# A change to a kernel

A Trainium2 kernel in raw Bass. Each change is traced through the code before it is run; then its result is given, and at the end why.

## The inputs

The reference program's inputs, by name, type and shape:

~~~text
x: float32 [50000, 256]
src: int32 [12500]
dst: int32 [12500]
edge_attr_256: float32 [12500, 256]
L0_gnn_W1: float32 [256, 512]
L0_gnn_b1: float32 [512]
L0_gnn_bn_gamma: float32 [512]
L0_gnn_bn_beta: float32 [512]
L0_gnn_W2: float32 [512, 256]
L0_gnn_b2: float32 [256]
L0_gnn_ln_w: float32 [256]
L0_gnn_ln_b: float32 [256]
L0_gnn_gn_w: float32 [256]
L0_gnn_gn_b: float32 [256]
L0_gnn_gn_ms: float32 [256]
L1_gnn_W: float32 [256, 256]
L1_gnn_M: float32 [256, 256]
~~~

## The kernel

This version passes the check below. Parts that the changes do not touch are left out, as marked.

~~~python
# ... lines 1 to 7 stand in the diff
ALU = mybir.AluOpType
ACT = mybir.ActivationFunctionType
NODES, CH, HID, EDGES = 50000, 256, 512, 12500
P = 128
T = 3
TILES = NODES // P
GROUPS = TILES // T
REST = NODES - P * TILES
NG = GROUPS + 1
GC = P * T
TW = 4
WHOLE = TILES // TW
NW = WHOLE + 2
GW = P * TW
UW, RU = 24, 8
KC = CH // P
HC = HID // P
EP = P - 1
ET = -(-EDGES // EP)
EREST = EDGES - EP * (ET - 1)
# ... lines 28 to 33 stand in the diff
    k, u, r, n = at
    return k - lag, (u - lag) % n, r + (u - lag) // n, n
def ring(at, size):
    k, u, r, n = at
    assert n % size == 0
    return u % size, r * (n // size) + u // size
def is_int(k):
    return isinstance(k, int)
def inside(at, n):
    return not is_int(at[0]) or 0 <= at[0] < n
def after(eng, sem, count):
    if not is_int(count) or count > 0:
        eng.wait_ge(sem, count)
# ... lines 47 to 57 left out
def wide_shape(k):
    if not is_int(k) or k < WHOLE:
        return P, TW
    return (P, TILES - WHOLE * TW) if k == WHOLE else (REST, 1)
# ... lines 62 to 64 left out
def wide_rows(table, k):
    if is_int(k) and k == NW - 1:
        return table[P * TILES:NODES, :].rearrange("(p t) c -> p t c", t=1)
    n = wide_shape(k)[1]
# ... lines 69 to 81 stand in the diff
        step((k, k % unroll, k // unroll, unroll))
GU, EU = 8, 6
EH = EU // 2
AHEAD = 12
def mixed_rounds(eng, group, edge, group_flush, edge_flush):
    def one_round(i):
        for u in range(GU):
            group(back((i * GU + u, u, i, GU), -AHEAD))
            if u % 4 < 3:
                e = u // 4 * 3 + u % 4
                edge((i * EU + e, e, i, EU))
    full = NG // GU
# ... lines 94 to 101 left out
    for j in range(max(len(left), len(tiles))):
        for kind, k in left[j:j + 1] + tiles[j:j + 1]:
            if kind == "g":
                group((k, k % GU, k // GU, GU))
            else:
# ... lines 107 to 113 stand in the diff
    sorted_src = nc.dram_tensor("sorted_src", (ST * P, 1), I32, kind="Internal").ap()
# ... lines 115 to 127 stand in the diff
            phase.append(nc.alloc_semaphore(name))
            return phase[-1]
# ... lines 130 to 133 left out
        bank = [ctx.enter_context(nc.psum_tensor(f"bank{i}", [P, 512], FP32)) for i in range(2)]
        pair = [ctx.enter_context(nc.psum_tensor(f"pair{i}", [P, 2, 512], FP32)) for i in range(3)]
        ident = sb("ident", [P, P])
# ... lines 137 to 145 left out
        Ws = sb("Ws", [P, KC, CH])
# ... lines 147 to 150 left out
        unsorted = sb("unsorted", [1, 1], I32)
        index = sb("index", [P, ET, 4], I32)
# ... lines 153 to 158 stand in the diff
        bnA = sb("bnA", [P, HC])
# ... lines 160 to 165 stand in the diff
        b2v, lnwv, lnbv, gnwv, gnbv, gnmsv = (vec[:, 12 + 2 * i:14 + 2 * i] for i in range(6))
        def dst_columns(t):
            return dst_table[bass.ds(t * P, P)].rearrange("(a n) -> a n", a=1).broadcast_to([P, P])
# ... lines 169 to 171 left out
        consts = sem("consts")
        pool_consts = sem("pool_consts")
        ident_zero = sem("ident_zero")
# ... lines 175 to 180 stand in the diff
        idx_chain = sem("idx_chain")
# ... lines 182 to 209 left out
        ea_in = [sem(f"ea_in{s}") for s in range(EU)]
# ... lines 211 to 217 stand in the diff
        evar_done = sem("evar_done")
# ... lines 219 to 236 left out
        GH = 4
        with ExitStack() as scope, nc.Block() as block:
            zeros = sb("zeros", [P, 512], scope=scope)
            vec_rows = sb("vec_rows", [24, P], scope=scope)
            dst_f = sb("dst_f", [P, ET], scope=scope)
            last_of = sb("last_of", [P, ET], scope=scope)
# ... lines 243 to 248 stand in the diff
            next_rows = sb("next_rows", [ET, P], I32, scope=scope)
            rows_f = sb("rows_f", [ET, 3, P], scope=scope)
            src_f = sb("src_f", [P, ET], scope=scope)
# ... lines 252 to 271 left out
            hr = sb("hr", [P, GH, T, CA], scope=scope)
# ... lines 273 to 276 left out
            e_d = sb("e_d", [P, EU, CH], scope=scope)
# ... lines 278 to 284 left out
            idx = sb("idx", [P, EU, 4], I32, scope=scope)
# ... lines 286 to 292 left out
            def _(sp):
# ... lines 294 to 301 left out
                def edge(at):
# ... lines 303 to 315 left out
                    if inside(at, ET):
# ... lines 317 to 319 left out
                        sp.dma_start(sum_table[bass.ds(t * P, P), :], e_tot[:, s, 0:CH]).then_inc(sum_out[s], 16)
                group((0, 0, 0, GU))
                sp.wait_ge(pads, 1)
                full = EP * (ET - 1)
                for tile, table, shift in ((src_rows, src, 0), (dst_rows, dst, 0), (next_rows, dst, 1)):
                    sp.dma_start(tile[0:ET - 1, 1:P],
# ... lines 326 to 334 stand in the diff
                unsorted_sp = sp.value_load(unsorted[0:1, 0:1], min_val=0, max_val=1)
# ... lines 336 to 348 left out
                sp.dma_start(W1s[:], W1.rearrange("(k p) n -> p k n", p=P)).then_inc(split_loaded, 16)
# ... lines 350 to 360 stand in the diff
                             ).then_inc(ids_in, 16)
                sp.dma_start(ids[0:REST, (NW - 1) * TW:(NW - 1) * TW + 1], id_table[P * TILES:NODES, :]).then_inc(ids_in, 16)
# ... lines 363 to 366 left out
            def _(pool):
# ... lines 368 to 381 left out
                def edge(at):
# ... lines 383 to 387 left out
                    pool.indirect_dma_start(e_s[:, s, :], None, x[:, :],
                                            bass.IndirectOffsetOnAxis(ap=idx[:, s, 0:1], axis=0),
                                            bounds_check=NODES - 1, oob_is_err=False).then_inc(sd_in[s], 16)
# ... lines 391 to 394 left out
                    pool.indirect_dma_start(e_d[:, s, :], None, x[:, :],
                                            bass.IndirectOffsetOnAxis(ap=idx[:, s, 1:2], axis=0),
                                            bounds_check=NODES - 1, oob_is_err=False).then_inc(sd_in[s], 16)
                    if is_int(t) and t == 0:
                        pool.wait_ge(ids_clear, 32)
                    pool.indirect_dma_start(id_table[:, :],
# ... lines 401 to 406 stand in the diff
                                   pattern=[[-1, P]], channel_multiplier=1).then_inc(ident_made, 1)
                pool.iota(edge_id[:], [[P, ET]], base=0, channel_multiplier=1).then_inc(pool_consts, 1)
                pool.wait_ge(flag_made, 1)
                with pool.If(pool.value_load(unsorted[0:1, 0:1], min_val=0, max_val=1) > 0):
                    pool.iota(order_i[:], [[1, CW]], base=0, channel_multiplier=0).then_inc(pool_consts, 1)
                    pool.memset(edge_pairs[:], NO_ROW).then_inc(pairs_clear, 1)
                    pool.wait_ge(pairs_clear, 1)
                    full = P * (ST - 1)
# ... lines 415 to 535 left out
            def _(dve):
# ... lines 537 to 571 left out
                def edge(at):
# ... lines 573 to 625 left out
                    if inside(six, ET):
# ... lines 627 to 630 left out
                        dve.scalar_tensor_tensor(out=e_q[:, s, 0:CH + 1], in0=e_tot[:, s, 0:CH + 1],
                                                 scalar=once_last[:, bass.ds(t, 1)], in1=e_hd[:, s, 0:CH + 1], op0=ALU.mult,
# ... lines 633 to 640 stand in the diff
                dve.memset(zeros[:], 0.0).then_inc(consts, 1)
# ... lines 642 to 647 left out
                dve.reduce_max(falls[:, P:P + 1], falls[:, 1:P], axis=mybir.AxisListType.X).then_inc(falls_made, 1)
                dve.wait_ge(falls_turned, 1)
                dve.reduce_max(any_fall[:], pair[1][0:1, 1, 0:ET], axis=mybir.AxisListType.X).then_inc(falls_made, 1)
# ... lines 651 to 708 left out
                dve.tensor_scalar(key_tmp[:], last_of[:], -float(NO_ROW), float(NO_ROW), ALU.mult,
                                  ALU.add).then_inc(idx_chain, 1)
                dve.wait_ge(idx_chain, 4)
                dve.tensor_tensor(key_tmp[:], key_tmp[:], dst_f[:], ALU.add).then_inc(idx_chain, 1)
                dve.wait_ge(idx_chain, 5)
                dve.tensor_copy(index[:, :, 2], key_tmp[:])
                dve.wait_ge(pool_consts, 1)
# ... lines 716 to 721 stand in the diff
                                         op0=ALU.mult, op1=ALU.mult).then_inc(index_made, 1)
# ... lines 723 to 737 left out
            def _(pe):
# ... lines 739 to 781 left out
                pe.transpose(pair[1][0:1, 1, 0:ET], falls[:, P:P + 1], ident[0:ET, 0:ET]).then_inc(falls_turned, 1)
                pe.wait_ge(falls_made, 3)
                pe.wait_ge(rows_float, 1)
                for j in range(3):
                    pe.transpose(pair[1][:, 0, j * P:j * P + ET], rows_f[:, j, :], ident[0:ET, 0:ET])
                pe.matmul(pair[1][:, 1, 0:ET], rows_f[:, 1, P - 1:P].broadcast_to([ET, P]), ident[0:ET, 0:ET],
                          start=True, stop=True).then_inc(turned, 1)
# ... lines 789 to 794 stand in the diff
# ... lines 795 to 800 left out
        N = float(NODES)
        bn_ready = sem("bn_ready")
# ... lines 803 to 808 stand in the diff
        y_stays = sb("y_stays", [P, KEPT, KC, GW], scope=kept)
        def stays(k):
            return is_int(k) and k < KEPT
        x2_in = [sem(f"x2_in{s}") for s in range(NU)]
# ... lines 813 to 821 stand in the diff
        t2_made = sem("t2_made")
# ... lines 823 to 830 left out
        yst_done = sem("yst_done")
        hT_ps, z_ps, y_ps = pair[0], [pair[1][:, 0, :], pair[1][:, 1, :], pair[2][:, 0, :], pair[2][:, 1, :]], bank
        with ExitStack() as scope, nc.Block() as block:
            xr = sb("xr2", [P, NU, TW, CH], scope=scope)
            ar = sb("ar2", [P, AU, TW, CH], scope=scope)
            hr = sb("hr2", [P, AU, TW, CH], scope=scope)
# ... lines 837 to 842 left out
# ... lines 843 to 850 stand in the diff
                return y_stays[:, k, :, :] if stays(k) else yr[:, s, :, :]
            @block.sync
            def _(sp):
                def step(at):
                    if inside(at, NW):
                        k = at[0]
                        s, used = ring(at, NU)
                        p, n = wide_shape(k)
                        if is_int(k) and k < KEPT + NU:
                            after(sp, h2n_done, k - NU + 1)
                        else:
                            after(sp, xh_out[s], 16 * (used - KEPT // NU))
                        sp.dma_start(xbuf(k, s)[0:p, 0:n, :], wide_rows(x, k)).then_inc(x2_in[s], 16)
                    three = back(at, 3)
                    if inside(three, NW) and not stays(three[0]):
                        k = three[0]
                        s, _ = ring(three, NU)
                        p, n = wide_shape(k)
                        sp.wait_ge(xh2_done, k + 1)
                        sp.dma_start(wide_rows(xh_table, k), xr[0:p, s, 0:n, :]).then_inc(xh_out[s], 16)
                    six = back(at, 6)
                    if inside(six, NW) and not stays(six[0]):
                        k = six[0]
                        s, _ = ring(six, AU)
                        n = wide_columns(k)
# ... lines 876 to 921 stand in the diff
# ... lines 922 to 972 left out
                def step(at):
                    keep_y(back(at, 2))
                    keep_high(back(at, -1))
                    pieces = norm(back(at, -2))
                    for m in range(HC):
                        hidden(at, m)
                        for piece in (pieces[0:2], pieces[2:4], [], [])[m]:
                            piece()
# ... lines 981 to 995 left out
            def _(dve):
# ... lines 997 to 1017 left out
                def stats(at, c):
# ... lines 1019 to 1025 left out
                    one = dve.bn_stats(yst[:, c, bass.ds(k, 1), :].rearrange("p a b -> p (a b)"),
# ... lines 1027 to 1032 stand in the diff
                    k = at[0]
# ... lines 1034 to 1038 left out
                def low(at, m):
# ... lines 1040 to 1045 left out
                    dve.tensor_tensor(rL[:, s, m, 0:n], r32[:, m, 0:n], rH[:, s, m, 0:n].bitcast(FP32),
                                      ALU.subtract).then_inc(rl_kept, 1)
                def step(at):
                    stats(back(at, 2), 0)
                    keep_low(back(at, -1))
                    stats(back(at, 2), 1)
                    high(at, 0)
                    low(at, 0)
                    high(at, 1)
                    low(at, 1)
                    add(back(at, -2))
                    high(at, 2)
# ... lines 1058 to 1063 stand in the diff
                    ins.then_inc(c0, 1)
                    dve.wait_ge(c0, count[0])
# ... lines 1066 to 1088 left out
                link(dve.reciprocal(small[:, 6, :], small[:, 4, :]))
                link(dve.tensor_tensor(bnA[:], small[:, 6, :], gammav, ALU.mult))
# ... lines 1091 to 1097 stand in the diff
                    if not inside(at, NW):
# ... lines 1099 to 1108 left out
                    last.then_inc(t2_made, 1)
# ... lines 1110 to 1138 left out
                def step(at):
                    first = is_int(at[0]) and at[0] == 0
                    if not first:
                        turn(back(at, -1))
                    for m in range(HC):
                        hidden(at, m)
                        if first and m == 1:
                            turn(back(at, -1))
                        output(back(at, 1), m)
# ... lines 1148 to 1168 left out
        mu_in = sem("mu_in")
# ... lines 1170 to 1178 left out
        row = [small[:, i, 0:2] for i in range(16)]
# ... lines 1180 to 1182 left out
        def skipped(s):
# ... lines 1184 to 1190 stand in the diff
        g_done = sem("g_done")
        gt_made = sem("gt_made")
        x1_done = sem("x1_done")
# ... lines 1194 to 1203 left out
        early_in = sem("early_in")
# ... lines 1205 to 1211 left out
        with ExitStack() as scope, nc.Block() as block:
# ... lines 1213 to 1215 left out
            x1r = sb("x1r", [P, RU, TW, CH], scope=scope)
# ... lines 1217 to 1219 left out
            slot = sb("slot", [P, UW // RU, RU * TW], I32, scope=scope)
# ... lines 1221 to 1230 left out
            def _(sp):
                def load(at):
# ... lines 1233 to 1238 left out
                    if not (is_int(k) and k < RL):
                        sp.wait_ge(x1_done, k - RL + 1)
                        sp.wait_ge(g_done, k - RL + 1)
# ... lines 1242 to 1254 stand in the diff
                    late = back(at, 8)
                    if inside(late, NW):
                        k = late[0]
                        s, _ = ring(late, OL)
                        p, n = wide_shape(k)
                        sp.wait_ge(o_done, k + 1)
                        sp.dma_start(wide_rows(out, k), orr[0:p, s, 0:n, :]).then_inc(o_out[s], 16)
                for k in range(KEPT, RL):
# ... lines 1263 to 1269 stand in the diff
            @block.gpsimd
            def _(pool):
                def set_slots(r, part):
                    first = r * UW + part * RU
                    if is_int(r) and first >= NW:
                        return
# ... lines 1276 to 1282 stand in the diff
                    if u in (3, 11):
                        set_slots(r, u // RU + 1)
                    if u == 19:
                        set_slots(r + 1, 0)
                    if not inside(at, NW):
                        return
                    s, _ = ring(at, RU)
                    part = u // RU
                    p, n = wide_shape(k)
                    pool.wait_ge(slot_set, 3 * r + 1 + part)
# ... lines 1293 to 1311 stand in the diff
                def step(at):
# ... lines 1313 to 1363 left out
            def _(dve):
                def step(at):
                    one = back(at, 1)
                    if inside(one, NW):
                        k = one[0]
                        s, used = ring(one, RL)
                        b, bused = ring(one, RU)
                        p, n = wide_shape(k)
                        if not stays(k):
# ... lines 1373 to 1379 stand in the diff
                        dve.tensor_tensor(flat(x1r[:, b, :, :], p, n), flat(xh, p, n),
                                          flat(pair[0][:, :, :], p, n), ALU.add).then_inc(x1_done, 1)
# ... lines 1382 to 1418 left out
                    if inside(seven, NW):
# ... lines 1420 to 1425 left out
                        dve.scalar_tensor_tensor(out=flat(orr[:, s, :, :], p, n), in0=flat(pair[2][:, :, :], p, n),
                                                 scalar=0.0, in1=flat(x1r[:, b, :, :], p, n),
                                                 op0=ALU.max, op1=ALU.add).then_inc(o_done, 1)
                count = [0]
                def link(ins):
                    count[0] += 1
# ... lines 1432 to 1441 stand in the diff
                link(dve.tensor_tensor(row[1], row[0], row[0], ALU.mult))
                dve.tensor_tensor(row[2], row[1], V, ALU.add).then_inc(vg_in, 1)
                dve.wait_ge(vg_made, 1)
                dve.tensor_copy(row[3], vg.broadcast_to([P, 2])).then_inc(v1_made, 1)
# ... lines 1446 to 1467 left out
            def _(pe):
                def step(at):
                    if inside(at, NW):
# ... lines 1471 to 1475 left out
                        for j in range(n):
                            for c in range(KC):
# ... lines 1478 to 1483 stand in the diff
                        s, _ = ring(five, 2)
                        p, n = wide_shape(k)
# ... lines 1486 to 1504 left out
                pe.wait_ge(mu_in, 1)
# ... lines 1506 to 1509 left out
                for c in range(KC):
# ... lines 1511 to 1516 stand in the diff
        XU = 28
# ... lines 1518 to 1520 left out
        s4_in = [sem(f"s4_in{s}") for s in range(XU)]
        d4_in = [sem(f"d4_in{s}") for s in range(XU)]
# ... lines 1523 to 1537 left out
        with ExitStack() as scope, nc.Block() as block:
# ... lines 1539 to 1562 left out
            def _(sp):
# ... lines 1564 to 1570 left out
                def step(at):
                    load_index(back(at, -2))
                    t = at[0]
                    s, _ = ring(at, XH)
                    after(sp, sel4_done, t - XH + 1)
                    sp.nop(nofuse=True)
                    sp.dma_start(e_bc[:, s, :], dst_columns(t)).then_inc(bc4_in[s], 16)
                    load_targets(back(at, -2))
                def load_targets(at):
# ... lines 1580 to 1582 left out
                    s, _ = ring(at, XU)
# ... lines 1584 to 1590 stand in the diff
                load_targets((1, 1, 0, XU))
                rounds(sp, step, ET - 2, XU, 2, 2)
            @block.gpsimd
            def _(pool):
                def step(at):
                    if inside(at, ET) and not is_early(at[0]):
                        t = at[0]
                        s, used = ring(at, XU)
                        after(pool, hn4_done, t - XU + 1)
# ... lines 1600 to 1607 stand in the diff
                        s, used = ring(late, XU)
                        if is_early(t):
                            pool.wait_ge(idx4_in[s], 16)
                        pool.wait_ge(o4_done, t + 1)
                        pool.nop(nofuse=True)
                        pool.indirect_dma_start(out[:, :], bass.IndirectOffsetOnAxis(ap=idx[:, s, 2:3], axis=0),
                                                e_o[:, s, :], None, bounds_check=NODES - 1,
                                                oob_is_err=False).then_inc(o4_out[s], 16)
# ... lines 1616 to 1715 left out
            def _(pe):
                def step(at):
# ... lines 1718 to 1734 left out
                    if inside(five, ET):
# ... lines 1736 to 1740 left out
                        parts = [(e_hT, Ws, c) for c in range(KC)] + [(e_sT, Ms, c) for c in range(KC)]
                        for i, (a, w, c) in enumerate(parts):
# ... lines 1743 to 1748 stand in the diff
# ... lines 1749 to 1764 left out
~~~

## The check

Each version is built for the chip and then run in the instruction-level simulator with its race detector on. The run must end, and the outputs must be finite and agree with the reference within bounds. A version can fail by a data race, a semaphore race, a deadlock, NaN or inf, wrong values, a read of memory that it has not written, or a refusal by the build. The simulator fills memory that was never written with NaN and refuses most reads of bytes that still belong to an earlier tile.

## Change 1, to the kernel above

~~~diff
--- before.py
+++ after.py
@@ -1,7 +1,6 @@
 import concourse.bass as bass
 from concourse import mybir
 from contextlib import ExitStack
-import math
 FP32 = mybir.dt.float32
 FP32R = mybir.dt.float32r
 I32 = mybir.dt.int32
@@ -28,6 +27,9 @@
 ST = -(-EDGES // P)
 SREST = EDGES - P * (ST - 1)
 NO_ROW = 1 << 20
+FREE = ET * P + NODES
+CLEAR, CLEARS = 100, 5
+MIDDLE = 13
 EPS = 1e-5
 CA = CH + 16
 def back(at, lag):
@@ -69,13 +71,18 @@
     return table[0:P * TILES, :].rearrange("(p t) c -> p t c", t=TILES)[:, bass.ds(k * TW, n), :]
 def group_block(table, k):
     return table[k] if is_int(k) else table[bass.ds(k, 1)].rearrange("a p c n -> (a p) c n")
-def rounds(eng, step, steps, unroll, peel, flush):
+def rounds(eng, step, steps, unroll, peel, flush, middle=None):
     def one_round(i):
         for u in range(unroll):
             step((i * unroll + u, u, i, unroll))
     full = steps // unroll
     for i in range(peel):
         one_round(i)
+    if middle is not None:
+        with eng.Fori(peel, MIDDLE) as i:
+            one_round(i)
+        middle()
+        peel = MIDDLE
     with eng.Fori(peel, full) as i:
         one_round(i)
     for k in range(full * unroll, steps + flush):
@@ -107,7 +114,7 @@
                 edge((k, k % EU, k // EU, EU))
 def gnn_kernel(nc, x, src, dst, edge_attr, W1, b1, bn_gamma, bn_beta, W2, b2, ln_w, ln_b,
                gn_w, gn_b, gn_ms, W, M, out):
-    sum_table = nc.dram_tensor("sum_table", (ET * P, CH), FP32, kind="Internal").ap()
+    sum_table = nc.dram_tensor("sum_table", (ET * P + P, CH), FP32, kind="Internal").ap()
     index_table = nc.dram_tensor("index_table", (P, ET, 4), I32, kind="Internal").ap()
     id_table = nc.dram_tensor("id_table", (NODES, 1), I32, kind="Internal").ap()
     dst_table = nc.dram_tensor("dst_table", (ET * P,), I32, kind="Internal").ap()
@@ -115,13 +122,13 @@
     sorted_dst = nc.dram_tensor("sorted_dst", (ST * P, 1), I32, kind="Internal").ap()
     sorted_attr = nc.dram_tensor("sorted_attr", (ST * P, CH), FP32, kind="Internal").ap()
     xh_table = nc.dram_tensor("xh_table", (NODES, CH), FP32, kind="Internal").ap()
-    x1_table = nc.dram_tensor("x1_table", (NODES, CH), FP32, kind="Internal").ap()
-    x1d_table = nc.dram_tensor("x1d_table", (ET * P, CH), FP32, kind="Internal").ap()
+    x1_table = nc.dram_tensor("x1_table", (FREE, CH), FP32, kind="Internal").ap()
+    source_table = nc.dram_tensor("source_table", (NODES, 1), I32, kind="Internal").ap()
+    place_table = nc.dram_tensor("place_table", (NODES, 1), I32, kind="Internal").ap()
     yT_table = nc.dram_tensor("yT_table", (NW, P, KC, GW), FP32, kind="Internal").ap()
     with ExitStack() as ctx:
         def sb(name, shape, dt=FP32, scope=ctx, side="left"):
-            size = 4 * math.prod(shape[1:])
-            return scope.enter_context(nc.sbuf_tensor(name, shape, dt, side=side, align_bytes=512 if size >= 512 else 64))
+            return scope.enter_context(nc.sbuf_tensor(name, shape, dt, side=side, align_bytes=64))
         weights = ctx.enter_context(ExitStack())
         phase = []
         def sem(name):
@@ -153,6 +160,8 @@
         rstd = sb("rstd", [P, NG * T])
         nmr = sb("nmr", [P, NG * T])
         ids = sb("ids", [P, 4 * UW * TW + RU * TW], I32)
+        source_slot = sb("source_slot", [P, ET], I32)
+        places = sb("places", [P, 4 * UW * TW + RU * TW], I32)
         sums = sb("sums", [P, 4])
         mh = sb("mh", [P, 2])
         small = sb("small", [P, 16, 4])
@@ -160,6 +169,7 @@
         bnC = sb("bnC", [P, HC])
         yst = sb("yst", [P, KC, NW, 6])
         ymv = sb("ymv", [P, KC, 2])
+        y_parts = sb("y_parts", [P, KC, 2, 2])
         gnP = sb("gnP", [P, KC])
         gnQ = sb("gnQ", [P, KC])
         b1v, gammav, betav = vec[:, 0:4], vec[:, 4:8], vec[:, 8:12]
@@ -175,6 +185,8 @@
         ident_made = sem("ident_made")
         pads = sem("pads")
         ids_clear = sem("ids_clear")
+        blank_ids = sem("blank_ids")
+        blank_out = sem("blank_out")
         rows_float = sem("rows_float")
         ends_made = sem("ends_made")
         turned = sem("turned")
@@ -211,7 +223,6 @@
         id_out = [sem(f"id_out{s}") for s in range(EU)]
         sum_out = [sem(f"sum_out{s}") for s in range(EU)]
         got_index = sem("got_index")
-        index_out = sem("index_out")
         ids_set = sem("ids_set")
         ids_in = sem("ids_in")
         est_done = sem("est_done")
@@ -243,6 +254,7 @@
             once_last = sb("once_last", [P, ET], scope=scope)
             carry_key = sb("carry_key", [P, ET], scope=scope)
             edge_id = sb("edge_id", [P, ET], I32, scope=scope)
+            no_source = sb("no_source", [P, TILES], I32, scope=scope)
             no_rows = sb("no_rows", [P, TILES], I32, scope=scope)
             src_rows = sb("src_rows", [ET, P], I32, scope=scope)
             dst_rows = sb("dst_rows", [ET, P], I32, scope=scope)
@@ -326,9 +338,15 @@
                                  table[shift:shift + full].rearrange("(t p) -> t p", p=EP)).then_inc(idx_loaded, 16)
                     sp.dma_start(tile[ET - 1:ET, 1:1 + EREST - shift],
                                  table[full + shift:EDGES].rearrange("(a p) -> a p", a=1)).then_inc(idx_loaded, 16)
+                sp.wait_ge(blank_ids, 1)
                 sp.dma_start(id_table[0:P * TILES, :].rearrange("(p t) a -> p (t a)", t=TILES),
                              no_rows[:]).then_inc(ids_clear, 16)
                 sp.dma_start(id_table[P * TILES:NODES, :], no_rows[0:REST, 0:1]).then_inc(ids_clear, 16)
+                sp.wait_ge(consts, 1)
+                sp.dma_start(source_table[0:P * TILES, :].rearrange("(p t) a -> p (t a)", t=TILES),
+                             no_source[:]).then_inc(blank_out, 16)
+                sp.dma_start(source_table[P * TILES:NODES, :], no_source[0:REST, 0:1]).then_inc(blank_out, 16)
+                sp.dma_start(sum_table[ET * P:ET * P + P, :], zeros[:, 0:CH]).then_inc(blank_out, 16)
                 for k in range(1, 4):
                     group((k, k, 0, GU))
                 sp.wait_ge(flag_made, 1)
@@ -350,11 +368,10 @@
                 sp.dma_start(W2s[:], W2.rearrange("(k p) n -> p k n", p=P)).then_inc(split_loaded, 16)
                 sp.wait_ge(dst_out, 16)
                 sp.wait_ge(index_made, 1)
-                sp.dma_start(index_table[:, :, :], index[:]).then_inc(index_out, 16)
                 for k in range(GU, AHEAD):
                     group((k, k % GU, k // GU, GU))
                 mixed_rounds(sp, group, edge, 0, 8)
-                sp.wait_ge(index_out, 16)
+                sp.wait_ge(blank_out, 48)
                 sp.wait_ge(ids_clear, 32)
                 sp.wait_ge(ids_set, 1)
                 sp.dma_start(ids[:, 0:TILES], id_table[0:P * TILES, :].rearrange("(p t) a -> p (t a)", t=TILES)
@@ -401,6 +418,7 @@
                                             bass.IndirectOffsetOnAxis(ap=idx[:, s, 2:3], axis=0),
                                             idx[:, s, 3:4], None,
                                             bounds_check=NODES - 1, oob_is_err=False).then_inc(id_out[s], 16)
+                pool.iota(no_rows[:], [[0, TILES]], base=ET * P, channel_multiplier=1).then_inc(blank_ids, 1)
                 pool.memset(ident[:], 0.0).then_inc(ident_zero, 1)
                 pool.wait_ge(ident_zero, 1)
                 pool.affine_select(out=ident[:], in_=ident[:], compare_op=ALU.not_equal, fill=1.0, base=0,
@@ -633,8 +651,8 @@
                                                  op1=ALU.add).then_inc(q_done, 1)
                 dve.memset(src_rows[:], 0)
                 dve.memset(dst_rows[:], NO_ROW)
-                dve.memset(next_rows[:], NO_ROW + 1)
-                dve.memset(no_rows[:], NO_ROW).then_inc(pads, 1)
+                dve.memset(next_rows[:], NO_ROW + 1).then_inc(pads, 1)
+                dve.memset(no_source[:], FREE)
                 dve.memset(ones[:], 1.0)
                 dve.memset(mean_of[:], 1.0 / CH)
                 dve.memset(eps[:], EPS)
@@ -716,6 +734,7 @@
                 dve.tensor_copy(index[:, :, 3], edge_id[:])
                 dve.tensor_scalar(real_edge[:], dst_f[:], float(NODES), 2.0, ALU.is_lt, ALU.mult).then_inc(idx_chain, 1)
                 dve.wait_ge(idx_chain, 6)
+                dve.tensor_scalar(source_slot[:], src_f[:], float(ET * P), None, ALU.add)
                 dve.memset(er_factor[:, :, 0], 1.0)
                 dve.tensor_tensor(er_factor[:, :, 1], last_of[:], real_edge[:], ALU.mult)
                 dve.scalar_tensor_tensor(out=once_last[:], in0=last_of[:], scalar=0.5, in1=real_edge[:],
@@ -789,6 +808,9 @@
                 for k in range(AHEAD):
                     group((k, k % GU, k // GU, GU))
                 mixed_rounds(pe, group, edge, 3, 7)
+        def turn_over(pe, target, times):
+            for _ in range(times):
+                pe.matmul(target, ident[:], Ws[:].rearrange("p a b -> p (a b)"), start=True, stop=True)
         next_phase()
         c0 = sem("c0")
         d_copied = sem("d_copied")
@@ -803,6 +825,7 @@
         NU = 4
         AU = 2
         KEPT = 2 * NU
+        MOST = NW - 7
         NPEEL = KEPT // NU + 2
         kept = ctx.enter_context(ExitStack())
         xh_kept = sb("xh_kept", [P, KEPT, TW, CH], scope=kept)
@@ -813,9 +836,14 @@
         a2_in = [sem(f"a2_in{s}") for s in range(AU)]
         y_out = [sem(f"y_out{s}") for s in range(AU)]
         xh_out = [sem(f"xh_out{s}") for s in range(NU)]
-        blank_made = sem("blank_made")
         slots_clear = sem("slots_clear")
-        a2_clear = sem("a2_clear")
+        sources_out = sem("sources_out")
+        places_in = sem("places_in")
+        places_set = sem("places_set")
+        places_joined = sem("places_joined")
+        places_out = sem("places_out")
+        looked_up = sem("looked_up")
+        index_out = sem("index_out")
         h2n_done = sem("h2n_done")
         xh2_done = sem("xh2_done")
         h2_done = sem("h2_done")
@@ -843,8 +871,7 @@
             rH = sb("rH", [P, 2, HC, GW], FP32R, scope=scope)
             rL = sb("rL", [P, 2, HC, GW], FP32R, scope=scope)
             yr = sb("yr", [P, AU, KC, GW], scope=scope)
-            blank = sb("blank", [P, CH], scope=scope)
-            idx = sb("idx2", [P, AU, TW], I32, scope=scope)
+            targets = sb("targets", [P, 4 * UW * TW + RU * TW], I32, scope=scope)
             def xbuf(k, s):
                 return xh_kept[:, k, :, :] if stays(k) else xr[:, s, :, :]
             def ybuf(k, s):
@@ -876,46 +903,97 @@
                         sp.wait_ge(y_kept, k + 1)
                         sp.dma_start(group_block(yT_table, k)[:, :, 0:n], yr[:, s, :, 0:n]).then_inc(y_out[s], 16)
                     if inside(at, ET):
-                        if is_int(at[0]) and at[0] == 0:
-                            sp.wait_ge(blank_made, 1)
-                        sp.dma_start(x1d_table[bass.ds(at[0] * P, P), :], blank[:]).then_inc(slots_clear, 16)
+                        sp.dma_start(x1_table[bass.ds(at[0] * P, P), :], sum_table[ET * P:ET * P + P, :]).then_inc(slots_clear, 16)
+                        clear(at[0])
+                def clear(i):
+                    first = i * CLEAR * CLEARS + ET * P
+                    sp.dma_start(x1_table[bass.ds(first, CLEAR * CLEARS), :].rearrange("(a p) c -> a p c", a=CLEARS),
+                                 sum_table[ET * P:ET * P + CLEAR, :].rearrange("(a p) c -> a p c", a=1).broadcast_to(
+                                     [CLEARS, CLEAR, CH])).then_inc(slots_clear, 16)
+                for i in range(ET, NODES // (CLEAR * CLEARS)):
+                    clear(i)
                 rounds(sp, step, WHOLE - 2, NU, NPEEL, NW - WHOLE + 2 + 6)
-                sp.wait_ge(slots_clear, 16 * ET)
+                sp.wait_ge(slots_clear, 16 * (ET + NODES // (CLEAR * CLEARS)))
                 for s in range(AU):
                     sp.wait_ge(y_out[s], 16 * (-(-(NW - s) // AU) - KEPT // AU))
                 for s in range(NU):
                     sp.wait_ge(xh_out[s], 16 * (-(-(NW - s) // NU) - KEPT // NU))
             @block.gpsimd
             def _(pool):
-                def step(at):
-                    if inside(at, NW):
-                        k = at[0]
-                        s, _ = ring(at, AU)
-                        p, n = wide_shape(k)
-                        after(pool, t2_made, k - AU + 1)
+                def gather(k):
+                    s = k % AU
+                    p, n = wide_shape(k)
+                    after(pool, t2_made, k - AU + 1)
+                    pool.nop(nofuse=True)
+                    for j in range(n):
+                        c = k * TW + j
+                        pool.indirect_dma_start(ar[0:p, s, j, :], None, sum_table[:, :],
+                                                bass.IndirectOffsetOnAxis(ap=ids[0:p, c:c + 1], axis=0),
+                                                bounds_check=ET * P + P - 1, oob_is_err=False
+                                                ).then_inc(a2_in[s], 16)
+                def residual(k):
+                    s, h = k % NU, k % AU
+                    p, n = wide_shape(k)
+                    pool.wait_ge(h2n_done, k + 1)
+                    pool.nop(nofuse=True)
+                    pool.tensor_tensor(xbuf(k, s)[0:p, 0:n, :], xbuf(k, s)[0:p, 0:n, :], hr[0:p, h, 0:n, :],
+                                       ALU.add).then_inc(xh2_done, 1)
+                def place_source(t):
+                    after(pool, sources_out, 16 * t)
+                    pool.nop(nofuse=True)
+                    pool.indirect_dma_start(source_table[:, :],
+                                            bass.IndirectOffsetOnAxis(ap=index[:, t, 0:1], axis=0),
+                                            source_slot[:, t:t + 1], None, bounds_check=NODES - 1,
+                                            oob_is_err=False).then_inc(sources_out, 16)
+                def load_places():
+                    pool.wait_ge(sources_out, 16 * ET)
+                    pool.wait_ge(places_set, 1)
+                    pool.nop(nofuse=True)
+                    pool.dma_start(places[:, 0:TILES], source_table[0:P * TILES, :].rearrange(
+                        "(p t) a -> p (t a)", t=TILES)).then_inc(places_in, 16)
+                    pool.dma_start(places[0:REST, (NW - 1) * TW:(NW - 1) * TW + 1],
+                                   source_table[P * TILES:NODES, :]).then_inc(places_in, 16)
+                def store_places():
+                    pool.wait_ge(places_joined, 3)
+                    pool.nop(nofuse=True)
+                    pool.dma_start(place_table[0:P * TILES, :].rearrange("(p t) a -> p (t a)", t=TILES),
+                                   places[:, 0:TILES]).then_inc(places_out, 16)
+                    pool.dma_start(place_table[P * TILES:NODES, :],
+                                   places[0:REST, (NW - 1) * TW:(NW - 1) * TW + 1]).then_inc(places_out, 16)
+                def look_up(t):
+                    if t == 0:
+                        pool.wait_ge(places_out, 32)
                         pool.nop(nofuse=True)
-                        pool.memset(ar[0:p, s, 0:n, :], 0.0)
-                        pool.tensor_copy(idx[0:p, s, 0:n], ids[0:p, bass.ds(k * TW, n)]).then_inc(a2_clear, 1)
-                        pool.wait_ge(a2_clear, k + 1)
+                    pool.indirect_dma_start(index[:, t, 1:2], None, place_table[:, :],
+                                            bass.IndirectOffsetOnAxis(ap=index[:, t, 0:1], axis=0),
+                                            bounds_check=NODES - 1, oob_is_err=False).then_inc(looked_up, 16)
+                def sources(k, half):
+                    if 2 <= k < 48:
+                        first = (2 * (k - 2) + half) * ET // 92
+                        for t in range(first, (2 * (k - 2) + half + 1) * ET // 92):
+                            place_source(t)
+                    if k == 49 and half == 0:
+                        load_places()
+                    if k == 54 and half == 1:
+                        store_places()
+                    if 55 <= k < 96:
+                        first = (2 * (k - 55) + half) * ET // 82
+                        for t in range(first, (2 * (k - 55) + half + 1) * ET // 82):
+                            look_up(t)
+                    if k == 97 and half == 0:
+                        pool.wait_ge(looked_up, 16 * ET)
                         pool.nop(nofuse=True)
-                        if is_int(k) and k == 1:
-                            pool.memset(blank[:], 0.0).then_inc(blank_made, 1)
-                        for j in range(n):
-                            pool.indirect_dma_start(ar[0:p, s, j, :], None, sum_table[:, :],
-                                                    bass.IndirectOffsetOnAxis(ap=idx[0:p, s, j:j + 1], axis=0),
-                                                    bounds_check=ET * P - 1, oob_is_err=False
-                                                    ).then_inc(a2_in[s], 16)
-                    two = back(at, 2)
-                    if inside(two, NW):
-                        k = two[0]
-                        s, _ = ring(two, NU)
-                        h, _ = ring(two, AU)
-                        p, n = wide_shape(k)
-                        pool.wait_ge(h2n_done, k + 1)
-                        pool.nop(nofuse=True)
-                        pool.tensor_tensor(xbuf(k, s)[0:p, 0:n, :], xbuf(k, s)[0:p, 0:n, :], hr[0:p, h, 0:n, :],
-                                           ALU.add).then_inc(xh2_done, 1)
-                rounds(pool, step, WHOLE - 2, NU, NPEEL, NW - WHOLE + 2 + 2)
+                        pool.dma_start(index_table[:, :, :], index[:]).then_inc(index_out, 16)
+                for k in range(NW + 2):
+                    if k < NW:
+                        gather(k)
+                    if k == 1:
+                        pool.memset(places[:], NO_ROW).then_inc(places_set, 1)
+                    sources(k, 0)
+                    if k >= 2:
+                        residual(k - 2)
+                    sources(k, 1)
+                pool.wait_ge(index_out, 16)
             @block.scalar
             def _(act):
                 def norm(at):
@@ -1027,6 +1105,19 @@
                                        ybuf(k, s)[:, c, 0:n])
                     if c == KC - 1:
                         one.then_inc(yst_done, 1)
+                def join_places():
+                    dve.wait_ge(places_in, 32)
+                    dve.tensor_scalar(targets[:], ids[:], float(ET * P), float(FREE), ALU.is_ge,
+                                      ALU.mult).then_inc(places_joined, 1)
+                    dve.wait_ge(places_joined, 1)
+                    dve.tensor_tensor(targets[:], targets[:], ids[:], ALU.add).then_inc(places_joined, 1)
+                    dve.wait_ge(places_joined, 2)
+                    dve.tensor_tensor(places[:], places[:], targets[:], ALU.min).then_inc(places_joined, 1)
+                def most(at):
+                    if is_int(at[0]) and at[0] in (MOST + 3, MOST + 5):
+                        c = (at[0] - MOST - 3) // 2
+                        dve.wait_ge(yst_done, MOST)
+                        dve.bn_aggr(y_parts[:, c, 0, :], yst[:, c, 0:MOST, :].rearrange("p a b -> p (a b)"))
                 def high(at, m):
                     if not inside(at, NW):
                         return
@@ -1058,6 +1149,7 @@
                     low(at, 2)
                     high(at, 3)
                     low(at, 3)
+                    most(at)
                 count = [0]
                 def link(ins):
                     count[0] += 1
@@ -1091,7 +1183,7 @@
                 link(dve.tensor_tensor(small[:, 7, :], bnA[:], small[:, 5, :], ALU.mult))
                 dve.tensor_tensor(bnC[:], small[:, 7, :], betav, ALU.add).then_inc(bn_ready, 1)
                 add((1, 1, 0, NU))
-                rounds(dve, step, WHOLE - 2, NU, NPEEL, NW - WHOLE + 2 + 2)
+                rounds(dve, step, WHOLE - 2, NU, NPEEL, NW - WHOLE + 2 + 2, join_places)
             @block.tensor
             def _(pe):
                 def turn(at):
@@ -1184,7 +1276,6 @@
             return 1 if s < KEPT else 0
         xh_in = [sem(f"xh_in{s}") for s in range(RL)]
         y_in = [sem(f"y_in{s}") for s in range(RL)]
-        x1_out = [sem(f"x1_out{s}") for s in range(RU)]
         o_out = [sem(f"o_out{s}") for s in range(OL)]
         xd_out = [sem(f"xd_out{s}") for s in range(RU)]
         slot_set = sem("slot_set")
@@ -1242,13 +1333,6 @@
                     sp.dma_start(xh_slot(s)[0:p, 0:n, :], wide_rows(xh_table, k)).then_inc(xh_in[s], 16)
                     sp.dma_start(y_slot(s)[:, :, 0:c], group_block(yT_table, k)[:, :, 0:c]).then_inc(y_in[s], 16)
                 def step(at):
-                    two = back(at, 2)
-                    if inside(two, NW):
-                        k = two[0]
-                        s, _ = ring(two, RU)
-                        p, n = wide_shape(k)
-                        sp.wait_ge(x1_done, k + 1)
-                        sp.dma_start(wide_rows(x1_table, k), x1r[0:p, s, 0:n, :]).then_inc(x1_out[s], 16)
                     ahead = back(at, -LEAD)
                     if not is_int(ahead[0]) or ahead[0] >= RL:
                         load(ahead)
@@ -1263,7 +1347,6 @@
                     load((k, k, 0, UW))
                 rounds(sp, step, WHOLE - LEAD, UW, 1, LEAD + NW - WHOLE + 9)
                 for s in range(RU):
-                    sp.wait_ge(x1_out[s], 16 * (-(-(NW - s) // RU)))
                     sp.wait_ge(xd_out[s], 16 * sum(wide_shape(k)[1] for k in range(s, NW, RU)))
                 for s in range(OL):
                     sp.wait_ge(o_out[s], 16 * (-(-(NW - s) // OL)))
@@ -1276,7 +1359,7 @@
                     for s in range(RU):
                         after(pool, xd_out[s], 16 * TW * (3 * r - 2 + part))
                     pool.nop(nofuse=True)
-                    pool.tensor_copy(slot[:, part, :], ids[:, bass.ds(first * TW, RU * TW)]
+                    pool.tensor_copy(slot[:, part, :], places[:, bass.ds(first * TW, RU * TW)]
                                      ).then_inc(slot_set, 1)
                 def step(at):
                     k, u, r, _ = at
@@ -1293,19 +1376,19 @@
                     pool.wait_ge(x1_done, k + 1)
                     pool.nop(nofuse=True)
                     for j in range(n):
-                        pool.indirect_dma_start(x1d_table[:, :],
+                        pool.indirect_dma_start(x1_table[:, :],
                                                 bass.IndirectOffsetOnAxis(ap=slot[0:p, part, s * TW + j:s * TW + j + 1], axis=0),
-                                                x1r[0:p, s, j, :], None, bounds_check=ET * P - 1,
+                                                x1r[0:p, s, j, :], None, bounds_check=FREE - 1,
                                                 oob_is_err=False).then_inc(xd_out[s], 16)
                 set_slots(0, 0)
                 rounds(pool, step, NW, UW, 1, 0)
                 for s in range(RU):
-                    pool.wait_ge(x1_out[s], 16 * (-(-(NW - s) // RU)))
+                    pool.wait_ge(xd_out[s], 16 * sum(wide_shape(k)[1] for k in range(s, NW, RU)))
                 pool.nop(nofuse=True)
                 for t in range(EARLY):
                     pool.indirect_dma_start(early_rows(t), None, x1_table[:, :],
-                                            bass.IndirectOffsetOnAxis(ap=index[:, t, 0:1], axis=0),
-                                            bounds_check=NODES - 1, oob_is_err=False).then_inc(early_in, 16)
+                                            bass.IndirectOffsetOnAxis(ap=index[:, t, 1:2], axis=0),
+                                            bounds_check=FREE - 1, oob_is_err=False).then_inc(early_in, 16)
                 pool.wait_ge(early_in, 16 * EARLY)
             @block.scalar
             def _(act):
@@ -1373,7 +1456,6 @@
                             dve.wait_ge(xh_in[s], 16 * (used + 1 - skipped(s)))
                         xh = xh_slot(s)
                         dve.wait_ge(gt_made, k + 1)
-                        after(dve, x1_out[b], 16 * bused)
                         after(dve, xd_out[b], 16 * TW * bused)
                         after(dve, h1_done, k - RU + 1)
                         after(dve, o_done, k - RU + 1)
@@ -1432,10 +1514,20 @@
                     ins.then_inc(c1, 1)
                     dve.wait_ge(c1, count[0])
                 for c in range(KC):
-                    last = dve.bn_aggr(ymv[:, c, :], yst[:, c, :, :].rearrange("p a b -> p (a b)"))
-                last.then_inc(mu_in, 1)
+                    last = dve.bn_aggr(y_parts[:, c, 1, :], yst[:, c, MOST:NW, :].rearrange("p a b -> p (a b)"))
+                E, V = ymv[:, :, 0], ymv[:, :, 1]
+                early = MOST * GW / NODES
+                link(last)
+                link(dve.tensor_tensor(row[13], y_parts[:, :, 0, 0], y_parts[:, :, 1, 0], ALU.subtract))
+                dve.scalar_tensor_tensor(out=E, in0=row[13], scalar=early, in1=y_parts[:, :, 1, 0],
+                                         op0=ALU.mult, op1=ALU.add).then_inc(mu_in, 1)
+                dve.scalar_tensor_tensor(out=row[13], in0=row[13], scalar=early * (1 - early), in1=row[13],
+                                         op0=ALU.mult, op1=ALU.mult)
+                link(dve.tensor_scalar(row[14], y_parts[:, :, 0, 1], early, None, ALU.mult))
+                link(dve.scalar_tensor_tensor(out=row[14], in0=y_parts[:, :, 1, 1], scalar=1 - early, in1=row[14],
+                                              op0=ALU.mult, op1=ALU.add))
+                link(dve.tensor_tensor(V, row[14], row[13], ALU.add))
                 dve.wait_ge(mu_in, 1)
-                E, V = ymv[:, :, 0], ymv[:, :, 1]
                 dve.wait_ge(mu_made, 1)
                 link(dve.tensor_copy(row[15], mu.broadcast_to([P, 2])))
                 link(dve.tensor_tensor(row[0], E, row[15], ALU.subtract))
@@ -1478,6 +1570,8 @@
                                 last = pe.transpose(tile_of(pair[0], j)[0:p, c * P:(c + 1) * P],
                                                     gr[:, s, c, j * P:j * P + p], ident[:])
                         last.then_inc(gt_made, 1)
+                        if is_int(k) and k < 6:
+                            turn_over(pe, bank[0][:, :], 1)
                     five = back(at, 5)
                     if inside(five, NW):
                         k = five[0]
@@ -1511,6 +1605,7 @@
                     last = pe.matmul(vg, mean_of[:], row[2][:, c:c + 1], start=c == 0, stop=c == KC - 1)
                 last.then_inc(vg_made, 1)
                 pe.wait_ge(v1_made, 1)
+                turn_over(pe, bank[0][:, :], 4)
                 rounds(pe, step, NW, UW, 1, 6)
         kept.close()
         next_phase()
@@ -1584,7 +1679,7 @@
                     after(sp, hn4_done, t - XU + 1)
                     after(sp, o4_done, t - XU + 1)
                     sp.nop(nofuse=True)
-                    sp.dma_start(e_d[:, s, :], x1d_table[bass.ds(t * P, P), :]).then_inc(d4_in[s], 16)
+                    sp.dma_start(e_d[:, s, :], x1_table[bass.ds(t * P, P), :]).then_inc(d4_in[s], 16)
                 load_index((0, 0, 0, XU))
                 load_index((1, 1, 0, XU))
                 load_targets((0, 0, 0, XU))
@@ -1600,8 +1695,8 @@
                         pool.wait_ge(idx4_in[s], 16 * (used + 1))
                         pool.nop(nofuse=True)
                         pool.indirect_dma_start(source_rows(s), None, x1_table[:, :],
-                                                bass.IndirectOffsetOnAxis(ap=idx[:, s, 0:1], axis=0),
-                                                bounds_check=NODES - 1, oob_is_err=False).then_inc(s4_in[s], 16)
+                                                bass.IndirectOffsetOnAxis(ap=idx[:, s, 1:2], axis=0),
+                                                bounds_check=FREE - 1, oob_is_err=False).then_inc(s4_in[s], 16)
                     late = back(at, LATE)
                     if inside(late, ET):
                         t = late[0]
@@ -1743,6 +1838,7 @@
                             last = pe.matmul(u_ps[ring(five, 2)[0]], a[:, s, c, :], w[:, c, :],
                                              start=i == 0, stop=i == len(parts) - 1)
                         last.then_inc(u4_made, 1)
+                turn_over(pe, pair[2][:, 0, :], 6)
                 rounds(pe, step, ET, XU, 2, 5)
 _INS = ['x', 'src', 'dst', 'edge_attr_256', 'L0_gnn_W1', 'L0_gnn_b1', 'L0_gnn_bn_gamma', 'L0_gnn_bn_beta',
         'L0_gnn_W2', 'L0_gnn_b2', 'L0_gnn_ln_w', 'L0_gnn_ln_b', 'L0_gnn_gn_w', 'L0_gnn_gn_b', 'L0_gnn_gn_ms',
~~~

### Trace

**Step 1. The diff in order.**
- Constants: FREE, CLEAR, CLEARS and MIDDLE are added. `rounds` gains `middle`, `sum_table` gains P rows and `x1_table` has FREE rows. `x1d_table` goes; `source_table` and `place_table` arrive.
- `sb` aligns to 64 bytes. `source_slot`, `places`, `y_parts` and `no_source` are new.
- Block 1: `no_rows` comes from a Pool iota (`blank_ids`), three blank stores use `blank_out`, `source_slot` is computed, and the `index_table` store leaves.
- Block 2: Sync clears `x1_table`. Pool is unrolled with `place_source`, `load_places`, `store_places` and `look_up`; Vector gets `join_places` and `most`.
- Block 3: the `x1_out` path goes, the scatter uses `places`, the mean and variance come from two parts, and `turn_over` writes `bank[0]`.
- Block 4: reads go to `x1_table`, gathers use column 1, and `turn_over` writes `pair[2][:, 0, :]`.

**Step 2. Constants.** TILES=390, REST=80, WHOLE=97, NW=99, ET=99, ET*P=12672, FREE=62672. Blocks 97 and 98 have shapes (128,2) and (80,1). MOST=92, KEPT=8, NPEEL=4.

**Step 3. Block 1 blanks.** Is `no_rows` written before it is stored? Sync waits `blank_ids` 1, incremented by the iota itself. `no_source` is set on Vector before `dve.memset(zeros[:], 0.0).then_inc(consts, 1)`, and Sync waits `consts` 1, so both sources exist. The printed increment of `consts` is Vector's; others would stand in lines left out. `pads` now rides on `next_rows`, the last of the three tiles that the first loads need. The three blank DMAs give 48, and `sp.wait_ge(blank_out, 48)` matches. Neither Pool's iota nor Vector's memsets wait on Sync, so no cycle appears.

**Step 4. Gathering sums without a memset.** An untouched node on partition p holds id 12672+p. Row 12672+p of `sum_table` is zero from `zeros[:, 0:CH]`, and the bound is 12799. Every row of `ar[0:p, s, j, :]` is thus written, so removing the memset leaves no unwritten bytes. For slot reuse, gather(k) waits `t2_made` >= k-1, which covers add(k-2), the last reader of slot k%2. Pending gathers target different slots, and each slot's next gather follows the add that waited for the former one.

**Step 5. Clears.** Clear i covers rows 12672+500i to 12672+500i+499; i=99 is issued before the rounds and 0..98 within them, so the last row is 62671. The other DMA covers rows 0..12671. The counts are 99+99+1=199, and the wait is 16*(99+100)=16*199. The source view is [1,100,256] broadcast to [5,100,256], while the destination is [5,100,256]. A source may repeat.

**Step 6. Source scatter.** `place_source(t)` waits 16t, so scatters follow one another. At k=2, half 0, the range is 0..0; at k=47, half 1, it ends at 92*99//92=99, so all 99 are issued. Can repeated indices in one DMA give a wrong result? The Trainium skill's DMA page says a repeated row keeps one writer's data. Each writer of node v carries 12672+v, because `source_slot` is `src_f` plus ET*P. Any winner is right. Pad indices are 0 with slot 12672, also consistent. How `src_f` is filled is in lines left out.

**Step 7. Joining.** `load_places` at k=49 waits 1584 and `places_set`, and gives `places_in` 32. Vector runs rounds 0..3, then 4..12, through step 51, then joins. A destination node keeps its id, since its target is below 12672. Another source gets min(12672+v, at least 75344) = 12672+v. A node of neither kind gets 62672, one beyond FREE-1, and is skipped. All values lie under 2^24, so Vector's fp32 arithmetic is exact. `places_joined` 1 and 2 separate the dependent operations. The full `ids` is read; its padding rests on `ids_set`, whose memset is left out.

**Step 8. Can the join deadlock?** Vector step 51 does add(53), needing gather(53). Pool reaches `store_places` only at k=54, half 1, after gather(54) and residual(52). Gather(54) needs `t2_made` 53, that is add(52), done at Vector step 50. Load_places at k=49 needs add(47), at Vector step 45. Residual(52) needs norm(52), issued at Scalar step 50. Sync's load for block 53 needs the store of block 49, whose residual precedes. The order is acyclic.

**Step 9. Lookup.** It starts at k=55 after `places_out` 32 and ends at k=95 with 82*99//82=99. At k=97 Pool waits `looked_up` 1584, stores `index`, and waits for it at the end. Storing earlier would have missed column 1; this does not.

**Step 10. Does another reader want column 1 as dst?** Block 4's compare lines are left out. The line `if is_early(t): pool.wait_ge(idx4_in[s], 16)` stands beside the wait on `o4_done`. Had the selection used `idx`, `o4_done` would already imply that load, which hints that its key comes from elsewhere. This stays a residual risk, not a finding.

**Step 11. Block 3 scatter.** Each node that is not skipped owns one row, so concurrent scatters hit distinct rows. `x1r` reuse waits `16 * TW * bused` on `xd_out`. The early gathers now wait the full `xd_out` sums of every slot, and read column 1. Removed `x1_out` had its waits removed on Sync, Pool and Vector.

**Step 12. Statistics.** The two `most` calls run at Vector steps 95 and 97, after stats 93; the last step is 100, so both occur. Weight 92*512/50000 = 0.94208; the remainder is 5*512+256+80=2896 nodes. E = m1+(m0-m1)e and V = e v0+(1-e)v1+e(1-e)d² are the exact merge. `row[13]` is waited through `c1` before E reads it. Its rewrite precedes the linked `row[14]` operations on the strictly FIFO Vector queue, and V follows two such waits. PE reads E only after `mu_in`. V is linked before `row[2]`.

**Step 13. Turn-over matmuls.** Operands are FP32, with 512 columns filling one bank. In block 3 the first group comes after `v1_made`, incremented by the copy out of `vg`. Printed steps use `pair[0]` and `pair[2]`; a use of `bank[0]` would be in lines left out. Block 4's call precedes its own PE steps, so it is in queue order with later PE writes. The load of `Ws` is left out.

**Step 14. Block 4 and space.** `e_d` reads rows t*128 below 12672, all cleared or scattered before block 4. The source gather bound FREE-1 admits both kinds of place. Added SBUF is about 2 KiB persistent, 1.5 KiB in block 1 (`no_source`) and 1.6 KiB in block 2, against a removed 1 KiB `blank` and less alignment padding; the total cannot be formed.

**Step 15. Weighing.** No printed line yields a fault. The riskiest new access is the source gather through column 1, closed by `pool.wait_ge(looked_up, 16 * ET)` before the store, and by the `xd_out` sums for the data. The doubts left are hidden readers of column 1, the load of `Ws`, and space. The forecast is that the version passes.

Verdict before the run: it passes the check (chance of passing: 77 in 100).

### Result

The version passed the check. It also gave the right result on a Trainium2 chip.

## Why change 1 passed

A near version deadlocked:

~~~text
DeadlockException: Deadlock detected!
simulate(): machine quiescent with 8 timeline(s) still parked — deadlock:
  Core 0: PE waits for DVE, DVE waits for PL, PL waits for PE.
  The program has branches, so an instruction said to be still to come may never run.
  Core 0: PE is stuck at I-10316 (EventSemaphore, just before kernel.py:1198): h2_done (Sem131) is 46 and must be >= 47. DVE I-9561 (TensorTensor, kernel.py:1082) would add 1, but comes 23 instructions after I-9497, where DVE is stuck; 8 more instructions would add to it.
[cut]
~~~

From that version to this one:

~~~diff
--- before.py
+++ after.py
@@ -30,4 +30,5 @@
 FREE = ET * P + NODES
 CLEAR, CLEARS = 100, 5
+MIDDLE = 13
 EPS = 1e-5
 CA = CH + 16
@@ -79,8 +80,8 @@
         one_round(i)
     if middle is not None:
-        with eng.Fori(peel, full // 2) as i:
+        with eng.Fori(peel, MIDDLE) as i:
             one_round(i)
         middle()
-        peel = full // 2
+        peel = MIDDLE
     with eng.Fori(peel, full) as i:
         one_round(i)
~~~

The riskiest place is where Vector runs `join_places`, because Vector stops there until `places_in` reaches 32, and Pool issues those loads only at k=49.

The near version put it at `full // 2`. With 95 steps in rounds of 4, full is 23, so the join came after round 10, step 43. Vector had by then done `add(back(at, -2))` up to add(45), so `h2_done` was 46. PE's `turn(back(at, -1))` for block 46 needs 47, which is the printed wait. `t2_made` then stays at 46. Pool passes gather(47), but gather(48) needs `after(pool, t2_made, k - AU + 1)`, that is 47. This is likely Pool's wait on PE; the printed part of the message names no Pool instruction. `load_places` at k=49 is never reached, so `dve.wait_ge(places_in, 32)` holds Vector for ever. The message's cycle PE, DVE, PL closes.

`MIDDLE = 13` moves the join after step 51, when add(53) is issued and `h2_done` reaches 54. Pool's gather(49) needs only `t2_made` 48, hence `h2_done` 48. `store_places`, which does wait for the join, comes at k=54 after gather(54), which needs `t2_made` 53. The rule, that every Vector increment Pool needs before `load_places`, directly or through another engine, must precede Vector's stop, comes from the code and the message.

The trace in hindsight. Step 8 decided it: it set the join after Vector step 51 against `load_places` at k=49 and found the order acyclic. One link there is false: "Gather(54) needs `t2_made` 53, that is add(52), done at Vector step 50"; "Load_places at k=49 needs add(47), at Vector step 45" is right but leaves out the same step on PE. `t2_made` is incremented by PE in `turn`; 53 is turn(52), at PE step 51, which in turn waits for `h2_done` from add(52). Likewise gather(49) needs `t2_made` 48, which is turn(47), at PE step 46. The conclusion stands. Step 4 also names add(k-2) as the last reader of the slot, but the wait it cites is for turn(k-2); the printed lines do not show that add is the last reader.

The result settles the doubts on space, hidden readers of column 1, the unseen load of `Ws`, the `ids` padding and the filling of `src_f`, all of which rested on left-out lines. Step 10 drew only a hint from the wait beside `o4_done`.

To carry over. When a blocking wait is inserted between loop rounds on one engine, compute the lookahead work issued by then and check that it carries the other engines to the instruction that satisfies the wait.
